# A change to a kernel

A Trainium2 kernel in raw Bass. Each change is traced through the code before it is run; then its result is given, and at the end why.

## The inputs

From the reference program:

~~~python
kernel_name = 'mk_macaron_d1_jaxref_r8_34c978'
_drawn_inputs = setup_inputs
def setup_inputs(seed: int=0):
    np.random.seed(seed)
    _w = jnp.asarray
    def _L0_attn_setup():
        import jax, jax.numpy as jnp
        import numpy as np
        D_MODEL = 128
        THRESH = 0.01
        key = jax.random.key(seed)
        kx, kw = jax.random.split(key)
        x = jax.random.normal(kx, (4, 256, D_MODEL), dtype=jnp.float32)
        W = jax.random.normal(kw, (D_MODEL, D_MODEL), dtype=jnp.float32) / np.sqrt(D_MODEL)
        return {'x': x, 'W': W}
    _L0_attn_in = _L0_attn_setup()
    def _L0_ffn_setup():
        import jax, jax.numpy as jnp
        import numpy as np
        B, S, D, H, E, K = (4, 256, 128, 512, 4, 2)
        key = jax.random.key(seed)
        ks = jax.random.split(key, 7)
        s1 = 1.0 / np.sqrt(D)
        s2 = 1.0 / np.sqrt(H)
        return {'x': jax.random.normal(ks[0], (B, S, D), jnp.float32), 'w1': jax.random.uniform(ks[1], (E, D, H), jnp.float32, -s1, s1), 'b1': jax.random.uniform(ks[2], (E, H), jnp.float32, -s1, s1), 'w2': jax.random.uniform(ks[3], (E, H, D), jnp.float32, -s2, s2), 'b2': jax.random.uniform(ks[4], (E, D), jnp.float32, -s2, s2), 'wr': jax.random.uniform(ks[5], (D, E), jnp.float32, -s1, s1), 'br': jax.random.uniform(ks[6], (E,), jnp.float32, -s1, s1)}
    _L0_ffn_in = _L0_ffn_setup()
    _d = {'L0_attn_x': _L0_attn_in['x'], 'L0_attn_W': _L0_attn_in['W'], 'L0_ffn_w1': _L0_ffn_in['w1'], 'L0_ffn_b1': _L0_ffn_in['b1'], 'L0_ffn_w2': _L0_ffn_in['w2'], 'L0_ffn_b2': _L0_ffn_in['b2'], 'L0_ffn_wr': _L0_ffn_in['wr'], 'L0_ffn_br': _L0_ffn_in['br']}
    _x0 = _d['L0_attn_x']
    _d['L0_attn_x'] = jax.random.normal(jax.random.fold_in(jax.random.key(seed), 1), (2, 1024, 128), dtype=_x0.dtype)
    del _x0
    return _d
def setup_inputs(seed=0):
    import zlib
    import numpy as np
    out = dict(_drawn_inputs(seed))
    spreads = {}
    factors = {'L0_attn_W': 200.0, 'L0_ffn_br': 2.893}
    for name, (base, spread) in spreads.items():
        noise = np.random.default_rng([zlib.crc32(name.encode()), seed]).standard_normal(out[name].shape)
        drawn = base * np.exp(spread * noise) if base else spread * noise
        out[name] = jnp.asarray(drawn.astype(out[name].dtype))
    for name, factor in factors.items():
        out[name] = (out[name] * factor).astype(out[name].dtype)
    return out
~~~

## The kernel

This version passes the check below. Parts that the changes do not touch are left out, as marked.

~~~python
from contextlib import ExitStack
import concourse.bass as bass
from concourse import mybir
F32 = mybir.dt.float32
F32R = mybir.dt.float32r
ALU = mybir.AluOpType
ACT = mybir.ActivationFunctionType
AX = mybir.AxisListType
P = 128
TOP_K = 2
THRESH = 0.01
LN_EPS = 1e-5
SUM_EPS = 1e-9
LAG = 3
NBUF = 4
CT = 4
def wait(engine, semaphore, count):
    if not isinstance(count, int) or count > 0:
        engine.wait_ge(semaphore, count)
def build(nc, x, W, w1, b1, w2, b2, wr, br, out):
    B, T, D = x.shape
    E, _, H = w1.shape
    assert D == P and T % (CT * P) == 0 and H % P == 0
    N = B * T
    CH = CT * P
    NCH = N // CH
    NT = N // P
    TB = T // P
    QB = T // CH
    HT = H // P
    K = E * HT
    TILES = NCH * K
    SCALE = float(D) ** -0.5
    assert K % NBUF == 0 and K == 16 and E == 4 and QB == 2 and NCH == 4
    GATE_STEP = [3, 7, 10, 12]
    BACK_STEP = 5
    XT_STEP, LOGIT_STEP, LOGIT_T_STEP = 6, 10, 12
    GATE_T_STEP = 1
    ATT_T_STEP = 14
    ROUTER_OPS = 14
    with ExitStack() as ctx:
        def sb(name, shape, dt=F32):
            return ctx.enter_context(nc.sbuf_tensor(name, shape, dt))
        def sem(name):
            return ctx.enter_context(nc.semaphore(name))
        X = sb("X", [P, NT, D])
        w1_raw = sb("w1_raw", [P, E, H])
        w1_hi, w1_lo = sb("w1_hi", [P, E, H], F32R), sb("w1_lo", [P, E, H], F32R)
        w2_raw = sb("w2_raw", [P, K, D])
# ... lines 50 to 54 left out
        gelu_b1 = sb("gelu_b1", [P, K])
# ... lines 56 to 58 left out
        ident = sb("ident", [P, P])
        before = sb("before", [P, E, E])
        gate_sel = sb("gate_sel", [2 * E, E, P], F32R)
        c_exp = sb("c_exp", [P, E])
        c_neg = sb("c_neg", [P, E])
        c_sum = sb("c_sum", [P, 1])
        y_shift = sb("y_shift", [P, E])
# ... lines 66 to 70 left out
        aT_hi, aT_lo = sb("aT_hi", [P, N], F32R), sb("aT_lo", [P, N], F32R)
# ... lines 72 to 101 left out
        h_hi, h_lo = sb("h_hi", [P, NBUF, CH], F32R), sb("h_lo", [P, NBUF, CH], F32R)
        y_sum = sb("y_sum", [P, CH])
        y_gated = sb("y_gated", [P, 2, CH])
        expS = sb("expS", [P, 2, T])
        kept = sb("kept", [P, 2 * CT, T])
        keptT_hi, keptT_lo = sb("keptT_hi", [P, 3, CH], F32R), sb("keptT_lo", [P, 3, CH], F32R)
        Z = sb("Z", [P, NT])
        Z_thresh = sb("Z_thresh", [P, NT])
        kept_sum = sb("kept_sum", [P, NT])
        inv_Z, vac, den, inv_den = (sb(n, [P, CT]) for n in ("inv_Z", "vac", "den", "inv_den"))
        attT = sb("attT", [P, CH])
        h_ps = ctx.enter_context(nc.psum_tensor("h_ps", [P, 4, CH], F32))
        y_ps = ctx.enter_context(nc.psum_tensor("y_ps", [P, 2, CH], F32))
        prep_ps = ctx.enter_context(nc.psum_tensor("prep_ps", [P, CH], F32))
        side_ps = ctx.enter_context(nc.psum_tensor("side_ps", [P, CH], F32))
# ... lines 117 to 121 left out
        wr_zero, wr_hi_done, wr_done, pool_const = (sem(n) for n in ("wr_zero", "wr_hi_done", "wr_done", "pool_const"))
        w1_hi_done, w2_hi_done, w1_lo0_done, w_lo_done = (
            sem(n) for n in ("w1_hi_done", "w2_hi_done", "w1_lo0_done", "w_lo_done"))
        bias_ps, bias_col_done, gelu_b1_done, c_ps, c_step = (
            sem(n) for n in ("bias_ps", "bias_col_done", "gelu_b1_done", "c_ps", "c_step"))
        w_sum_done, w_sum_ps, w_sum_all_done = (sem(n) for n in ("w_sum_done", "w_sum_ps", "w_sum_all_done"))
        xT_ps, xT_hi_done, xT_lo_done = sem("xT_ps"), sem("xT_hi_done"), sem("xT_lo_done")
        logit_ps, logit_rows_done, logitT_ps = sem("logit_ps"), sem("logit_rows_done"), sem("logitT_ps")
        router, tanh_done = sem("router"), sem("tanh_done")
        gateT_ps, gate_rows_done = sem("gateT_ps"), sem("gate_rows_done")
# ... lines 132 to 134 left out
            sem(n) for n in ("h_up", "h_gelu", "h_hi_done", "h_lo_done", "h_used"))
        aT_ps, aT_hi_done, aT_lo_done, aN_hi_done = (sem(n) for n in ("aT_ps", "aT_hi_done", "aT_lo_done", "aN_hi_done"))
        aN_lo_done = sem("aN_lo_done")
        score_ps, exp_done, thresh_done, kept_done = (sem(n) for n in ("score_ps", "exp_done", "thresh_done", "kept_done"))
        keptT_ps, keptT_hi_done, keptT_lo_done, keptT_used = (
            sem(n) for n in ("keptT_ps", "keptT_hi_done", "keptT_lo_done", "keptT_used"))
        attT_done, att_back, att_small, att_vac, att_out = (
# ... lines 142 to 145 left out
        def chunk(buf, c):
            return buf[:, bass.ds(c * CH, CH)]
        def x_tiles(c):
            return X[:, bass.ds(c * CT, CT), :]
# ... lines 150 to 174 left out
        def _(pe):
            mm, transpose = nc.tensor.matmul, nc.tensor.transpose
            def three_passes(ps, s_hi, s_lo, m_hi, m_lo, start=True, stop=True):
                mm(ps, s_lo, m_hi, start=start, stop=False)
                mm(ps, s_hi, m_lo, start=False, stop=False)
                return mm(ps, s_hi, m_hi, start=False, stop=stop)
            def up(ph, c, k):
                C = ph * NCH + c
                e, j = k // HT, k % HT
                if k == 0:
                    pe.wait_ge(xT_lo_done, C + 1)
                if isinstance(c, int) and C == 0 and j == 0:
                    pe.wait_ge(w1_hi_done, e + 1)
                    if e == 0:
                        pe.wait_ge(w1_lo0_done, 1)
                    else:
                        pe.wait_ge(w_lo_done, 2 * e)
                wait(pe, h_gelu, C * K + k - NBUF + 1)
                cols = slice(j * P, (j + 1) * P)
                three_passes(h_ps[:, k % NBUF, :], w1_hi[:, e, cols], w1_lo[:, e, cols],
                             chunk(xT_hi, c), chunk(xT_lo, c)).then_inc(h_up, 1)
            def down(ph, c, k):
                C = ph * NCH + c
                e, j = k // HT, k % HT
                if j == 0:
                    wait(pe, gated, C * E + e - 1)
                    if isinstance(c, int) and C == 0:
                        pe.wait_ge(w2_hi_done, e + 1)
                        pe.wait_ge(w_lo_done, 2 * e + 1)
                pe.wait_ge(h_lo_done, C * K + k + 1)
                last = three_passes(y_ps[:, e % 2, :], w2_hi[:, k, :], w2_lo[:, k, :],
                                    h_hi[:, k % NBUF, :], h_lo[:, k % NBUF, :],
                                    start=(j == 0), stop=(j == HT - 1))
                last.then_inc(h_used, 1)
            def normed_T(norm, C, ps, done):
                pe.wait_ge(norm.y_done, C + 1)
                for t in range(CT):
                    last = transpose(ps[:, t * P:(t + 1) * P], norm.y[:, t, :], ident[:])
                last.then_inc(done, 1)
# ... lines 214 to 222 left out
            def logits_T(C):
                for t in range(CT):
                    last = transpose(prep_ps[:, t * 2 * E:(t + 1) * 2 * E],
                                     logit_rows[:, t * P:(t + 1) * P], ident[0:2 * E, 0:2 * E])
                last.then_inc(logitT_ps, 1)
            def gates_T(C):
                pe.wait_ge(router, ROUTER_OPS * (C + 1))
                for t in range(CT):
                    last = transpose(prep_ps[0:2 * E, t * P:(t + 1) * P], gate_parts[:, t, :], ident[:])
                last.then_inc(gateT_ps, 1)
            def gate_broadcast(C, e, att_waits):
                if e == 0:
                    pe.wait_ge(gate_rows_done, C + 1)
                    if att_waits is not None:
                        wait(pe, aT_lo_done, att_waits)
                elif e == 1:
                    wait(pe, resid_done, C)
                wait(pe, gate_all_done, C * E + e)
                mm(side_ps[:], gate_sel[:, e, :], gate_rows[:], start=True, stop=True).then_inc(gate_all_ps, 1)
            def back(C, last_of_phase=False):
                pe.wait_ge(y_sum_done, (E - 1) * (C + 1))
                pe.wait_ge(gate_all_done, E * (C + 1) + (0 if last_of_phase else 1))
                for t in range(CT):
                    last = transpose(side_ps[:, t * P:(t + 1) * P], y_sum[:, t * P:(t + 1) * P], ident[:])
                last.then_inc(back_ps, 1)
            def ffn_chunk(ph, c, first=False, last=False):
                C = ph * NCH + c
                for k in range(K):
                    if k == LOGIT_T_STEP and not last:
                        pe.wait_ge(logit_rows_done, C + 2)
                    if k + LAG < K:
                        up(ph, c, k + LAG)
                    elif not last:
                        up(ph, c + 1, k + LAG - K)
                    if k == GATE_T_STEP:
                        if ph == 1 and first:
                            pe.wait_ge(att_out, NCH)
                        gates_T(C)
                    if k in GATE_STEP:
                        e = GATE_STEP.index(k)
                        gate_broadcast(C, e, (C - 1 if ph == 0 else NCH))
                    if k == BACK_STEP and not first:
                        back(C - 1)
                    if not last:
                        if k == XT_STEP:
                            x_T(C + 1)
                        if k == LOGIT_STEP:
                            router_logits(c + 1, C + 1)
                        if k == LOGIT_T_STEP:
                            logits_T(C + 1)
                    if k == ATT_T_STEP and ph == 0 and not first:
                        pe.wait_ge(gate_all_done, E * (C + 1))
                        normed_T(att_norm, C - 1, side_ps, aT_ps)
                    down(ph, c, k)
            def ffn(ph):
                ffn_chunk(ph, 0, first=True)
                with pe.Fori(1, NCH - 1) as c:
                    ffn_chunk(ph, c)
                ffn_chunk(ph, NCH - 1, last=True)
            pe.wait_ge(ident_done, 1)
            pe.wait_ge(bias_in, 32)
            transpose(side_ps[:, 0:K + E], bias_rows[:], ident[0:K + E, 0:K + E]).then_inc(bias_ps, 1)
            x_T(0)
            up(0, 0, 0)
            router_logits(0, 0)
            up(0, 0, 1)
            pe.wait_ge(logit_rows_done, 1)
            logits_T(0)
            up(0, 0, 2)
            pe.wait_ge(gelu_b1_done, 1)
            pe.wait_ge(bias_col_done, 1)
            for e in range(E):
                pe.wait_ge(w2_in[e], 16)
                for j in range(HT):
                    last = mm(side_ps[:, e:e + 1], w2_raw[:, e * HT + j, :], gelu_b1[:, e * HT + j:e * HT + j + 1],
                              start=(j == 0), stop=(j == HT - 1))
            last.then_inc(c_ps, 1)
            pe.wait_ge(c_step, 1)
            ffn(0)
            def scores(s, half):
                b = s // TB
                c = b * QB + half
                if half == 0:
                    wait(pe, exp_done, s - 1)
                    if s % TB == 0:
                        pe.wait_ge(aT_lo_done, (b + 1) * QB)
                tile = slice(s * P, (s + 1) * P)
                last = three_passes(h_ps[:, 2 * (s % 2) + half, :], aT_hi[:, tile], aT_lo[:, tile],
                                    chunk(aT_hi, c), chunk(aT_lo, c))
                if half == QB - 1:
                    last.then_inc(score_ps, 1)
            def kept_T(u):
                q, j = u // TB, u % TB
                if j == 0:
                    pe.wait_ge(kept_done, CT * (q + 1))
                if u == 0:
                    pe.wait_ge(gated, E * NCH)
                wait(pe, keptT_lo_done, u - 1)
                for t in range(CT):
                    last = transpose(y_ps[:, u % 2, t * P:(t + 1) * P],
                                     kept[:, (q * CT + t) % (2 * CT), j * P:(j + 1) * P], ident[:])
                last.then_inc(keptT_ps, 1)
            def attend(u):
                q, j = u // TB, u % TB
                tile = (q // QB) * TB + j
                if j == 0:
                    wait(pe, attT_done, q)
                    if q == 0:
                        pe.wait_ge(resid_done, NCH)
                        pe.wait_ge(aN_lo_done, QB)
                        pe.wait_ge(w_sum_all_done, 1)
                    if q == QB:
                        pe.wait_ge(aN_lo_done, NCH)
                pe.wait_ge(keptT_lo_done, u + 1)
                three_passes(side_ps[:], aN_hi[:, tile, :], aN_lo[:, tile, :],
                             keptT_hi[:, u % 3, :], keptT_lo[:, u % 3, :],
                             start=(j == 0), stop=(j == TB - 1)).then_inc(keptT_used, 1)
            def attend_back(q):
                pe.wait_ge(attT_done, q + 1)
                for t in range(CT):
                    last = transpose(prep_ps[:, t * P:(t + 1) * P], attT[:, t * P:(t + 1) * P], ident[:])
                last.then_inc(att_back, 1)
            for s in range(NT + 7):
                u = 2 * (s - CT - 1)
                if 0 <= u < NCH * TB:
                    kept_T(u)
                if s < NT:
                    scores(s, 0)
                if 0 <= u - 1 < NCH * TB:
                    attend(u - 1)
                if 0 <= u + 1 < NCH * TB:
                    kept_T(u + 1)
                if s < NT:
                    scores(s, 1)
                if 0 <= u < NCH * TB:
                    attend(u)
                if s == 1:
                    back(NCH - 1, last_of_phase=True)
                if s == 3:
                    pe.wait_ge(w_sum_done, 1)
                    pe.wait_ge(resid_done, NCH)
                    mm(side_ps[:, 0:D], w_sum[:].to_broadcast([P, P]), ident[:], start=True,
                       stop=True).then_inc(w_sum_ps, 1)
                if s == 5:
                    normed_T(att_norm, NCH - 1, prep_ps, aT_ps)
                if s >= 10 and (s - 10) % CT == 0 and (s - 10) // CT < NCH:
                    q = (s - 10) // CT
                    if q == 0:
                        pe.wait_ge(aT_lo_done, NCH)
                    if q == 2:
                        pe.wait_ge(router, ROUTER_OPS * NCH + 2)
                    attend_back(q)
                if s == 15:
                    pe.wait_ge(att_out, 2)
                    x_T(NCH)
                if s == 16:
                    router_logits(0, NCH)
                if s == 17:
                    pe.wait_ge(logit_rows_done, NCH + 1)
                    logits_T(NCH)
            pe.wait_ge(exp_done, NT)
            pe.wait_ge(keptT_lo_done, NCH * TB)
            pe.wait_ge(attT_done, NCH)
            for k in range(LAG):
# ... lines 387 to 390 left out
        def _(act):
            def copy(dst, src):
                return nc.scalar.activation(dst, src, ACT.Copy)
            def gelu(C, k):
                e = k // HT
                act.wait_ge(h_up, C * K + k + 1)
                wait(act, h_lo_done, C * K + k - NBUF + 1)
                nc.scalar.activation(h_full[:, k % NBUF, :], h_ps[:, k % NBUF, :], ACT.Gelu,
                                     bias=b1_col[:, k:k + 1]).then_inc(h_gelu, 1)
            def hi(C, k):
                act.wait_ge(h_gelu, C * K + k + 1)
                wait(act, h_used, C * K + k - NBUF + 1)
                copy(h_hi[:, k % NBUF, :], h_full[:, k % NBUF, :]).then_inc(h_hi_done, 1)
            def x_hi(c, C):
                act.wait_ge(xT_ps, C + 1)
                copy(chunk(xT_hi, c), prep_ps[:]).then_inc(xT_hi_done, 1)
            def a_hi(c, ps):
                act.wait_ge(aT_ps, c + 1)
                copy(chunk(aT_hi, c), ps[:]).then_inc(aT_hi_done, 1)
            def logit_copy(C):
                act.wait_ge(logit_ps, C + 1)
                copy(logit_rows[:], prep_ps[0:2 * E, :]).then_inc(logit_rows_done, 1)
            def tanh(C):
                act.wait_ge(router, ROUTER_OPS * C + 11)
                nc.scalar.activation(tanh_out[:], tanh_in[:], ACT.Tanh).then_inc(tanh_done, 1)
# ... lines 416 to 423 left out
            def w_split_hi(e, w):
                if w == 1:
                    act.wait_ge(w1_in[e], 16)
                    copy(w1_hi[:, e, :], w1_raw[:, e, :]).then_inc(w1_hi_done, 1)
                else:
                    act.wait_ge(w2_in[e], 16)
                    tiles = slice(e * HT, (e + 1) * HT)
                    copy(w2_hi[:, tiles, :], w2_raw[:, tiles, :]).then_inc(w2_hi_done, 1)
            def ffn_chunk(ph, c, first=False, last=False):
                C = ph * NCH + c
                for k in range(K):
                    if k == GATE_T_STEP + 1:
                        gate_row_copy(C)
                    if k - 1 in GATE_STEP:
                        gate_copy(C, GATE_STEP.index(k - 1))
                    if not last:
                        if k == XT_STEP + 1:
                            x_hi(c + 1, C + 1)
                        if k == LOGIT_STEP + 1:
                            logit_copy(C + 1)
                    if k == ATT_T_STEP + 1 and ph == 0 and not first:
                        a_hi(c - 1, side_ps)
                    if k + LAG < K:
                        gelu(C, k + LAG)
                    elif not last:
                        gelu(C + 1, k + LAG - K)
                    if k + LAG - 1 < K:
                        hi(C, k + LAG - 1)
                    elif not last:
                        hi(C + 1, k + LAG - 1 - K)
                    if k == LOGIT_T_STEP + 3 and not last:
                        tanh(C + 1)
                    if ph == 0 and first and k in (0, 2, 4, 6, 8):
                        w_split_hi(*[(1, 2), (2, 1), (2, 2), (3, 1), (3, 2)][k // 2])
            def ffn(ph):
                ffn_chunk(ph, 0, first=True)
                with act.Fori(1, NCH - 1) as c:
                    ffn_chunk(ph, c)
                ffn_chunk(ph, NCH - 1, last=True)
            def ffn_start(C):
                gelu(C, 0)
                gelu(C, 1)
                hi(C, 0)
                gelu(C, 2)
                hi(C, 1)
# ... lines 469 to 471 left out
            x_hi(0, 0)
            act.wait_ge(bias_col_done, 1)
            gelu(0, 0)
            w_split_hi(0, 2)
            logit_copy(0)
            gelu(0, 1)
            hi(0, 0)
            w_split_hi(1, 1)
            gelu(0, 2)
            hi(0, 1)
            tanh(0)
            ffn(0)
            def exp(s):
                act.wait_ge(score_ps, s + 1)
                wait(act, kept_done, s - 1)
                nc.scalar.activation(expS[:, s % 2, :],
                                     h_ps[:, 2 * (s % 2):2 * (s % 2) + 2, :].rearrange("p a n -> p (a n)"),
                                     ACT.Exp, scale=SCALE, accum_out=Z[:, s:s + 1]).then_inc(exp_done, 1)
            def kept_hi(u):
                act.wait_ge(keptT_ps, u + 1)
                wait(act, keptT_used, u - 2)
                copy(keptT_hi[:, u % 3, :], y_ps[:, u % 2, :]).then_inc(keptT_hi_done, 1)
            for s in range(NT + 7):
                u = 2 * (s - CT - 1)
                for v in (u, u + 1):
                    if 0 <= v < NCH * TB:
                        kept_hi(v)
                if s >= 9 and (s - 9) % CT == 0 and (s - 9) // CT < NCH:
                    q = (s - 9) // CT
                    act.wait_ge(keptT_used, TB * (q + 1))
                    wait(act, att_back, q)
                    copy(attT[:], side_ps[:]).then_inc(attT_done, 1)
                if s < NT:
                    exp(s)
                if s == 6:
                    a_hi(NCH - 1, prep_ps)
                if s == 15:
                    x_hi(0, NCH)
                if s == 16:
                    logit_copy(NCH)
                if s == 18:
                    tanh(NCH)
            ffn_start(NCH)
            ffn(1)
        @block.gpsimd
        def _(pool):
            gp = nc.gpsimd
            def rstd(norm, C):
                pool.wait_ge(norm.var_done, C + 1)
                gp.tensor_tensor(norm.var_eps[:], norm.mean_var[:, :, 1], eps[:], ALU.add).then_inc(norm.eps_done, 1)
                pool.wait_ge(norm.eps_done, C + 1)
                gp.tensor_tensor(norm.rstd[:], norm.var_eps[:], neg_half[:], ALU.pow).then_inc(norm.rstd_done, 1)
# ... lines 524 to 540 left out
            def ffn_chunk(ph, c, first=False, last=False):
                C = ph * NCH + c
                att = ph == 0 and not first
                if not first:
                    add_expert(C - 1, E - 1)
                if not last:
                    rstd(ffn_norm, C + 1)
                if ph == 0 and first:
                    for e, w in ((1, 2), (2, 1), (2, 2), (3, 1), (3, 2)):
                        w_split_lo(e, w)
                if att:
                    rstd(att_norm, C - 1)
                add_expert(C, 1)
                if att:
                    a_natural_lo(c - 1)
                add_expert(C, 2)
            def ffn(ph):
                ffn_chunk(ph, 0, first=True)
                with pool.Fori(1, NCH - 1) as c:
                    ffn_chunk(ph, c)
                ffn_chunk(ph, NCH - 1, last=True)
                add_expert(ph * NCH + NCH - 1, E - 1)
# ... lines 563 to 582 left out
        def _(dve):
            ve = nc.vector
            def norm_stats(norm, c):
                for t in range(CT):
                    last = ve.bn_stats(norm.stats[:, t, :], X[:, c * CT + t, :])
                last.then_inc(norm.stats_done, 1)
            def norm_var(norm):
                for t in range(CT):
                    last = ve.bn_aggr(norm.mean_var[:, t, :], norm.stats[:, t, :])
                last.then_inc(norm.var_done, 1)
            def normalise(norm, c, C):
                dve.wait_ge(norm.rstd_done, C + 1)
                for t in range(CT):
                    last = ve.tensor_scalar(norm.y[:, t, :], X[:, c * CT + t, :], norm.mean_var[:, t, 0:1],
                                            norm.rstd[:, t:t + 1], ALU.subtract, ALU.mult)
                last.then_inc(norm.y_done, 1)
            def x_lo(c, C):
                dve.wait_ge(xT_hi_done, C + 1)
                ve.tensor_tensor(chunk(xT_lo, c), prep_ps[:], chunk(xT_hi, c), ALU.subtract).then_inc(xT_lo_done, 1)
            def a_natural_hi(c):
                dve.wait_ge(att_norm.y_done, c + 1)
                ve.tensor_copy(aN_hi[:, bass.ds(c * CT, CT), :], att_norm.y[:]).then_inc(aN_hi_done, 1)
            def a_lo(c, ps):
                dve.wait_ge(aT_hi_done, c + 1)
                ve.tensor_tensor(chunk(aT_lo, c), ps[:], chunk(aT_hi, c), ALU.subtract).then_inc(aT_lo_done, 1)
# ... lines 608 to 649 left out
            def lo(C, k):
                dve.wait_ge(h_hi_done, C * K + k + 1)
                wait(dve, h_used, C * K + k - NBUF + 1)
                b = k % NBUF
                ve.tensor_tensor(h_lo[:, b, :], h_full[:, b, :], h_hi[:, b, :], ALU.subtract).then_inc(h_lo_done, 1)
            def gate(C, e):
                dve.wait_ge(h_used, C * K + (e + 1) * HT)
                dve.wait_ge(gate_all_done, C * E + e + 1)
                if e == 0:
                    wait(dve, back_ps, C)
                if e == E - 1:
                    dve.wait_ge(y_sum_done, C * (E - 1) + E - 3)
                dst = y_sum[:] if e == 0 else y_gated[:, e % 2, :]
                mul = ve.scalar_tensor_tensor(out=dst, in0=y_ps[:, e % 2, :], scalar=y_shift[:, e:e + 1],
                                              in1=gate_all[:, e % 2, :], op0=ALU.add, op1=ALU.mult)
                mul.then_inc(gated, 1)
            def residual(c, C):
                dve.wait_ge(back_ps, C + 1)
                ve.scalar_tensor_tensor(out=x_tiles(c), in0=side_ps[:].rearrange("p (t d) -> p t d", t=CT),
                                        scalar=0.25, in1=x_tiles(c), op0=ALU.mult, op1=ALU.add).then_inc(resid_done, 1)
            def ffn_chunk(ph, c, first=False, last=False):
                C = ph * NCH + c
                att = ph == 0 and not first
                for k in range(K):
                    if k == 0 and not first:
                        gate(C - 1, E - 1)
                    if k == 0:
                        router_gates(C)
                    if k == 0 and first and ph == 0:
                        for later in range(1, NCH):
                            dve.wait_ge(x_in[later], 16)
                    if k == 1 and not last:
                        dve.wait_ge(ffn_norm.stats_done, C + 2)
                    if k > HT and k % HT == 1:
                        gate(C, k // HT - 1)
                    if k == 6 and not first:
                        residual(c - 1, C - 1)
                    if k == 6 and att:
                        dve.wait_ge(resid_done, C)
                    if k == 7 and att:
                        dve.wait_ge(att_norm.stats_done, C)
                    if k == 8 and not last:
                        x_lo(c + 1, C + 1)
                    if k == 11 and att:
                        a_natural_hi(c - 1)
                    if k == 15 and att:
                        a_lo(c - 1, side_ps)
                    if k + LAG - 1 < K:
                        lo(C, k + LAG - 1)
                    elif not last:
                        lo(C + 1, k + LAG - 1 - K)
                    if k == 0 and not last:
                        norm_stats(ffn_norm, c + 1)
                    if k == 1 and not last:
                        norm_var(ffn_norm)
                    if k == 4 and not last:
                        wait(dve, xT_ps, C + 1)
                        normalise(ffn_norm, c + 1, C + 1)
                    if k == 6 and att:
                        norm_stats(att_norm, c - 1)
                    if k == 7 and att:
                        norm_var(att_norm)
                    if k == 10 and att:
                        wait(dve, aT_ps, C - 1)
                        wait(dve, aN_lo_done, C - 1)
                        normalise(att_norm, c - 1, C - 1)
                    if k == 12 and not last:
                        router_rank(C + 1)
                    if k == 13 and not last:
                        router_choice(C + 1)
            def ffn(ph):
                ffn_chunk(ph, 0, first=True)
                with dve.Fori(1, NCH - 1) as c:
                    ffn_chunk(ph, c)
                ffn_chunk(ph, NCH - 1, last=True)
# ... lines 725 to 755 left out
            ve.tensor_tensor(c_neg[:], b2_col, c_exp[:], ALU.subtract).then_inc(c_step, 1)
            dve.wait_ge(c_step, 3)
            ve.tensor_scalar(y_shift[:], c_neg[:], c_sum[:], None, ALU.add).then_inc(c_step, 1)
            dve.wait_ge(W_in, 16)
            ve.tensor_reduce(w_sum[:], W_raw[:], AX.X, ALU.add).then_inc(w_sum_done, 1)
            dve.wait_ge(c_step, 4)
            ffn(0)
            def threshold(s):
                dve.wait_ge(exp_done, s + 1)
                ve.tensor_scalar(Z_thresh[:, s:s + 1], Z[:, s:s + 1], THRESH, None, ALU.mult).then_inc(thresh_done, 1)
            def keep(s):
                dve.wait_ge(thresh_done, s + 1)
                q = s // CT
                wait(dve, keptT_ps, TB * (q - 1))
                ve.scalar_tensor_tensor(out=kept[:, s % (2 * CT), :], in0=expS[:, s % 2, :],
                                        scalar=Z_thresh[:, s:s + 1], in1=expS[:, s % 2, :], op0=ALU.is_ge,
                                        op1=ALU.mult, accum_out=kept_sum[:, s:s + 1]).then_inc(kept_done, 1)
            def kept_lo(u):
                dve.wait_ge(keptT_hi_done, u + 1)
                wait(dve, keptT_used, u - 2)
                ve.tensor_tensor(keptT_lo[:, u % 3, :], y_ps[:, u % 2, :], keptT_hi[:, u % 3, :],
                                 ALU.subtract).then_inc(keptT_lo_done, 1)
            def attention_sums(q):
                rows = slice(q * CT, (q + 1) * CT)
                dve.wait_ge(kept_done, CT * (q + 1))
                n = 4 * q
                ve.reciprocal(inv_Z[:], Z[:, rows]).then_inc(att_small, 1)
                ve.tensor_tensor(vac[:], Z[:, rows], kept_sum[:, rows], ALU.subtract).then_inc(att_small, 1)
                ve.scalar_tensor_tensor(out=den[:], in0=Z[:, rows], scalar=SUM_EPS, in1=kept_sum[:, rows],
                                        op0=ALU.mult, op1=ALU.add).then_inc(att_small, 1)
                dve.wait_ge(att_small, n + 3)
                ve.tensor_tensor(vac[:], vac[:], inv_Z[:], ALU.mult)
                ve.reciprocal(inv_den[:], den[:]).then_inc(att_small, 1)
                dve.wait_ge(att_small, n + 4)
            def attention_out(q):
                for t in range(CT):
                    xt = X[:, q * CT + t, :]
                    last = ve.scalar_tensor_tensor(out=xt, in0=w_sum_all[:], scalar=vac[:, t:t + 1], in1=xt,
                                                   op0=ALU.mult, op1=ALU.add)
                last.then_inc(att_vac, 1)
                dve.wait_ge(att_vac, q + 1)
                dve.wait_ge(att_back, q + 1)
                for t in range(CT):
                    xt = X[:, q * CT + t, :]
                    last = ve.scalar_tensor_tensor(out=xt, in0=prep_ps[:, t * P:(t + 1) * P], scalar=inv_den[:, t:t + 1],
                                                   in1=xt, op0=ALU.mult, op1=ALU.add)
                last.then_inc(att_out, 1)
            for s in range(NT + 7):
                u = 2 * (s - CT - 1)
                if s == 0:
                    gate(NCH - 1, E - 1)
                if s == 2:
                    residual(NCH - 1, NCH - 1)
                    dve.wait_ge(resid_done, NCH)
                    norm_stats(att_norm, NCH - 1)
                    dve.wait_ge(att_norm.stats_done, NCH)
                    norm_var(att_norm)
                if s == 4:
                    dve.wait_ge(aT_ps, NCH - 1)
                    dve.wait_ge(aN_lo_done, NCH - 1)
                    normalise(att_norm, NCH - 1, NCH - 1)
                    a_natural_hi(NCH - 1)
                    dve.wait_ge(w_sum_ps, 1)
                    ve.tensor_scalar(w_sum_all[:], side_ps[:, 0:D], 0.01, None, ALU.mult).then_inc(w_sum_all_done, 1)
                if 1 <= s <= NT:
                    threshold(s - 1)
                if 0 <= u < NCH * TB:
                    kept_lo(u)
                if 1 <= s <= NT:
                    keep(s - 1)
                if 0 <= u + 1 < NCH * TB:
                    kept_lo(u + 1)
                if s == 6:
                    a_lo(NCH - 1, prep_ps)
                if s == 11:
                    dve.wait_ge(att_out, 1)
                    norm_stats(ffn_norm, 0)
                    dve.wait_ge(ffn_norm.stats_done, NCH + 1)
# ... lines 834 to 842 left out
                if s >= 10 and (s - 10) % CT == 0 and (s - 10) // CT < NCH:
                    q = (s - 10) // CT
                    attention_sums(q)
                    attention_out(q)
            dve.wait_ge(att_out, NCH)
            lo(NCH, 0)
            lo(NCH, 1)
            ffn(1)
            gate(2 * NCH - 1, E - 1)
            residual(NCH - 1, 2 * NCH - 1)
_INS = ['L0_attn_x', 'L0_attn_W', 'L0_ffn_w1', 'L0_ffn_b1', 'L0_ffn_w2', 'L0_ffn_b2', 'L0_ffn_wr', 'L0_ffn_br']
def kernel(**inputs):
# ... lines 855 to 860 left out
    for name in _INS:
        a = _np.ascontiguousarray(inputs[name])
        arrays[f"in_{name}"] = a
        args.append(nc.dram_tensor(f"in_{name}", a.shape, _mybir.dt.from_np(a.dtype), kind="ExternalInput").ap())
    shape = inputs['L0_attn_x'].shape
    args.append(nc.dram_tensor("out_0", shape, _mybir.dt.float32, kind="ExternalOutput").ap())
# ... lines 867 to 870 left out
~~~

## The check

Each version is built for the chip and then run in the instruction-level simulator with its race detector on. The run must end, and the outputs must be finite and agree with the reference within bounds. A version can fail by a data race, a semaphore race, a deadlock, NaN or inf, wrong values, a read of memory that it has not written, or a refusal by the build. The simulator fills memory that was never written with NaN and refuses most reads of bytes that still belong to an earlier tile.

## Change 1, to the kernel above

~~~diff
--- before.py
+++ after.py
@@ -34,8 +34,10 @@
     assert K % NBUF == 0 and K == 16 and E == 4 and QB == 2 and NCH == 4
     GATE_STEP = [3, 7, 10, 12]
     BACK_STEP = 5
-    XT_STEP, LOGIT_STEP, LOGIT_T_STEP = 6, 10, 12
+    XT_STEP, LOGIT_STEP, LOGIT_T_STEP = 7, 10, 12
     GATE_T_STEP = 1
+    EARLY = 3
+    EARLY_STEPS = range(4, 4 + 2 * EARLY * 2, 2)
     ATT_T_STEP = 14
     ROUTER_OPS = 14
     with ExitStack() as ctx:
@@ -59,6 +61,7 @@
         ident = sb("ident", [P, P])
         before = sb("before", [P, E, E])
         gate_sel = sb("gate_sel", [2 * E, E, P], F32R)
+        c_row = sb("c_row", [1, E * D])
         c_exp = sb("c_exp", [P, E])
         c_neg = sb("c_neg", [P, E])
         c_sum = sb("c_sum", [P, 1])
@@ -102,9 +105,10 @@
         h_hi, h_lo = sb("h_hi", [P, NBUF, CH], F32R), sb("h_lo", [P, NBUF, CH], F32R)
         y_sum = sb("y_sum", [P, CH])
         y_gated = sb("y_gated", [P, 2, CH])
-        expS = sb("expS", [P, 2, T])
+        expS = sb("expS", [P, EARLY, T])
         kept = sb("kept", [P, 2 * CT, T])
-        keptT_hi, keptT_lo = sb("keptT_hi", [P, 3, CH], F32R), sb("keptT_lo", [P, 3, CH], F32R)
+        keptT_hi, keptT_lo = h_hi, h_lo
+        Z_half = sb("Z_half", [P, EARLY, 2])
         Z = sb("Z", [P, NT])
         Z_thresh = sb("Z_thresh", [P, NT])
         kept_sum = sb("kept_sum", [P, NT])
@@ -122,8 +126,8 @@
         wr_zero, wr_hi_done, wr_done, pool_const = (sem(n) for n in ("wr_zero", "wr_hi_done", "wr_done", "pool_const"))
         w1_hi_done, w2_hi_done, w1_lo0_done, w_lo_done = (
             sem(n) for n in ("w1_hi_done", "w2_hi_done", "w1_lo0_done", "w_lo_done"))
-        bias_ps, bias_col_done, gelu_b1_done, c_ps, c_step = (
-            sem(n) for n in ("bias_ps", "bias_col_done", "gelu_b1_done", "c_ps", "c_step"))
+        bias_ps, bias_col_done, gelu_b1_done, c_row_ps, c_row_done, c_ps, c_step = (
+            sem(n) for n in ("bias_ps", "bias_col_done", "gelu_b1_done", "c_row_ps", "c_row_done", "c_ps", "c_step"))
         w_sum_done, w_sum_ps, w_sum_all_done = (sem(n) for n in ("w_sum_done", "w_sum_ps", "w_sum_all_done"))
         xT_ps, xT_hi_done, xT_lo_done = sem("xT_ps"), sem("xT_hi_done"), sem("xT_lo_done")
         logit_ps, logit_rows_done, logitT_ps = sem("logit_ps"), sem("logit_rows_done"), sem("logitT_ps")
@@ -135,6 +139,8 @@
             sem(n) for n in ("h_up", "h_gelu", "h_hi_done", "h_lo_done", "h_used"))
         aT_ps, aT_hi_done, aT_lo_done, aN_hi_done = (sem(n) for n in ("aT_ps", "aT_hi_done", "aT_lo_done", "aN_hi_done"))
         aN_lo_done = sem("aN_lo_done")
+        early_score_ps, early_exp_done = sem("early_score_ps"), sem("early_exp_done")
+        early_Z_done = sem("early_Z_done")
         score_ps, exp_done, thresh_done, kept_done = (sem(n) for n in ("score_ps", "exp_done", "thresh_done", "kept_done"))
         keptT_ps, keptT_hi_done, keptT_lo_done, keptT_used = (
             sem(n) for n in ("keptT_ps", "keptT_hi_done", "keptT_lo_done", "keptT_used"))
@@ -245,19 +251,26 @@
                 for t in range(CT):
                     last = transpose(side_ps[:, t * P:(t + 1) * P], y_sum[:, t * P:(t + 1) * P], ident[:])
                 last.then_inc(back_ps, 1)
+            def early_scores(n):
+                s, half = n // 2, n % 2
+                if n == 0:
+                    pe.wait_ge(gate_rows_done, NCH)
+                    pe.wait_ge(aT_lo_done, QB)
+                wait(pe, early_exp_done, n)
+                tile = slice(s * P, (s + 1) * P)
+                three_passes(prep_ps[:], aT_hi[:, tile], aT_lo[:, tile],
+                             chunk(aT_hi, half), chunk(aT_lo, half)).then_inc(early_score_ps, 1)
             def ffn_chunk(ph, c, first=False, last=False):
                 C = ph * NCH + c
                 for k in range(K):
+                    if ph == 0 and last and k in EARLY_STEPS:
+                        early_scores(EARLY_STEPS.index(k))
                     if k == LOGIT_T_STEP and not last:
                         pe.wait_ge(logit_rows_done, C + 2)
                     if k + LAG < K:
                         up(ph, c, k + LAG)
                     elif not last:
                         up(ph, c + 1, k + LAG - K)
-                    if k == GATE_T_STEP:
-                        if ph == 1 and first:
-                            pe.wait_ge(att_out, NCH)
-                        gates_T(C)
                     if k in GATE_STEP:
                         e = GATE_STEP.index(k)
                         gate_broadcast(C, e, (C - 1 if ph == 0 else NCH))
@@ -274,6 +287,10 @@
                         pe.wait_ge(gate_all_done, E * (C + 1))
                         normed_T(att_norm, C - 1, side_ps, aT_ps)
                     down(ph, c, k)
+                    if k == GATE_T_STEP:
+                        if ph == 1 and first:
+                            pe.wait_ge(att_out, NCH)
+                        gates_T(C)
             def ffn(ph):
                 ffn_chunk(ph, 0, first=True)
                 with pe.Fori(1, NCH - 1) as c:
@@ -288,14 +305,18 @@
             up(0, 0, 1)
             pe.wait_ge(logit_rows_done, 1)
             logits_T(0)
-            up(0, 0, 2)
             pe.wait_ge(gelu_b1_done, 1)
             pe.wait_ge(bias_col_done, 1)
             for e in range(E):
                 pe.wait_ge(w2_in[e], 16)
                 for j in range(HT):
-                    last = mm(side_ps[:, e:e + 1], w2_raw[:, e * HT + j, :], gelu_b1[:, e * HT + j:e * HT + j + 1],
-                              start=(j == 0), stop=(j == HT - 1))
+                    last = mm(side_ps[0:1, e * D:(e + 1) * D], gelu_b1[:, e * HT + j:e * HT + j + 1],
+                              w2_raw[:, e * HT + j, :], start=(j == 0), stop=(j == HT - 1))
+            last.then_inc(c_row_ps, 1)
+            up(0, 0, 2)
+            pe.wait_ge(c_row_done, 1)
+            for e in range(E):
+                last = transpose(side_ps[:, e:e + 1], c_row[:, e * D:(e + 1) * D], ident[0:1, 0:1])
             last.then_inc(c_ps, 1)
             pe.wait_ge(c_step, 1)
             ffn(0)
@@ -303,7 +324,7 @@
                 b = s // TB
                 c = b * QB + half
                 if half == 0:
-                    wait(pe, exp_done, s - 1)
+                    wait(pe, exp_done, s - 1 - EARLY)
                     if s % TB == 0:
                         pe.wait_ge(aT_lo_done, (b + 1) * QB)
                 tile = slice(s * P, (s + 1) * P)
@@ -335,35 +356,35 @@
                         pe.wait_ge(aN_lo_done, NCH)
                 pe.wait_ge(keptT_lo_done, u + 1)
                 three_passes(side_ps[:], aN_hi[:, tile, :], aN_lo[:, tile, :],
-                             keptT_hi[:, u % 3, :], keptT_lo[:, u % 3, :],
+                             keptT_hi[:, u % NBUF, :], keptT_lo[:, u % NBUF, :],
                              start=(j == 0), stop=(j == TB - 1)).then_inc(keptT_used, 1)
             def attend_back(q):
                 pe.wait_ge(attT_done, q + 1)
                 for t in range(CT):
                     last = transpose(prep_ps[:, t * P:(t + 1) * P], attT[:, t * P:(t + 1) * P], ident[:])
                 last.then_inc(att_back, 1)
-            for s in range(NT + 7):
+            for s in range(EARLY, NT + 7):
                 u = 2 * (s - CT - 1)
                 if 0 <= u < NCH * TB:
                     kept_T(u)
                 if s < NT:
                     scores(s, 0)
-                if 0 <= u - 1 < NCH * TB:
-                    attend(u - 1)
+                if 0 <= u - 2 < NCH * TB:
+                    attend(u - 2)
                 if 0 <= u + 1 < NCH * TB:
                     kept_T(u + 1)
                 if s < NT:
                     scores(s, 1)
-                if 0 <= u < NCH * TB:
-                    attend(u)
-                if s == 1:
+                if 0 <= u - 1 < NCH * TB:
+                    attend(u - 1)
+                if s == 3:
                     back(NCH - 1, last_of_phase=True)
-                if s == 3:
+                if s == 4:
                     pe.wait_ge(w_sum_done, 1)
                     pe.wait_ge(resid_done, NCH)
                     mm(side_ps[:, 0:D], w_sum[:].to_broadcast([P, P]), ident[:], start=True,
                        stop=True).then_inc(w_sum_ps, 1)
-                if s == 5:
+                if s == 6:
                     normed_T(att_norm, NCH - 1, prep_ps, aT_ps)
                 if s >= 10 and (s - 10) % CT == 0 and (s - 10) // CT < NCH:
                     q = (s - 10) // CT
@@ -380,7 +401,7 @@
                 if s == 17:
                     pe.wait_ge(logit_rows_done, NCH + 1)
                     logits_T(NCH)
-            pe.wait_ge(exp_done, NT)
+            pe.wait_ge(exp_done, NT - EARLY)
             pe.wait_ge(keptT_lo_done, NCH * TB)
             pe.wait_ge(attT_done, NCH)
             for k in range(LAG):
@@ -429,6 +450,11 @@
                     act.wait_ge(w2_in[e], 16)
                     tiles = slice(e * HT, (e + 1) * HT)
                     copy(w2_hi[:, tiles, :], w2_raw[:, tiles, :]).then_inc(w2_hi_done, 1)
+            def early_exp(n):
+                s, half = n // 2, n % 2
+                act.wait_ge(early_score_ps, n + 1)
+                nc.scalar.activation(expS[:, s, half * CH:(half + 1) * CH], prep_ps[:], ACT.Exp, scale=SCALE,
+                                     accum_out=Z_half[:, s, half:half + 1]).then_inc(early_exp_done, 1)
             def ffn_chunk(ph, c, first=False, last=False):
                 C = ph * NCH + c
                 for k in range(K):
@@ -443,6 +469,8 @@
                             logit_copy(C + 1)
                     if k == ATT_T_STEP + 1 and ph == 0 and not first:
                         a_hi(c - 1, side_ps)
+                    if ph == 0 and last and k - 1 in EARLY_STEPS:
+                        early_exp(EARLY_STEPS.index(k - 1))
                     if k + LAG < K:
                         gelu(C, k + LAG)
                     elif not last:
@@ -477,33 +505,36 @@
             gelu(0, 1)
             hi(0, 0)
             w_split_hi(1, 1)
+            hi(0, 1)
+            act.wait_ge(c_row_ps, 1)
+            copy(c_row[:], side_ps[0:1, :]).then_inc(c_row_done, 1)
             gelu(0, 2)
-            hi(0, 1)
             tanh(0)
             ffn(0)
             def exp(s):
-                act.wait_ge(score_ps, s + 1)
-                wait(act, kept_done, s - 1)
-                nc.scalar.activation(expS[:, s % 2, :],
+                act.wait_ge(score_ps, s + 1 - EARLY)
+                wait(act, kept_done, s - EARLY + 1)
+                nc.scalar.activation(expS[:, s % EARLY, :],
                                      h_ps[:, 2 * (s % 2):2 * (s % 2) + 2, :].rearrange("p a n -> p (a n)"),
                                      ACT.Exp, scale=SCALE, accum_out=Z[:, s:s + 1]).then_inc(exp_done, 1)
             def kept_hi(u):
                 act.wait_ge(keptT_ps, u + 1)
-                wait(act, keptT_used, u - 2)
-                copy(keptT_hi[:, u % 3, :], y_ps[:, u % 2, :]).then_inc(keptT_hi_done, 1)
-            for s in range(NT + 7):
+                wait(act, keptT_used, u - NBUF + 1)
+                copy(keptT_hi[:, u % NBUF, :], y_ps[:, u % 2, :]).then_inc(keptT_hi_done, 1)
+            for s in range(EARLY, NT + 7):
                 u = 2 * (s - CT - 1)
-                for v in (u, u + 1):
-                    if 0 <= v < NCH * TB:
-                        kept_hi(v)
-                if s >= 9 and (s - 9) % CT == 0 and (s - 9) // CT < NCH:
-                    q = (s - 9) // CT
+                if 0 <= u < NCH * TB:
+                    kept_hi(u)
+                if s >= 10 and (s - 10) % CT == 0 and (s - 10) // CT < NCH:
+                    q = (s - 10) // CT
                     act.wait_ge(keptT_used, TB * (q + 1))
                     wait(act, att_back, q)
                     copy(attT[:], side_ps[:]).then_inc(attT_done, 1)
+                if 0 <= u + 1 < NCH * TB:
+                    kept_hi(u + 1)
                 if s < NT:
                     exp(s)
-                if s == 6:
+                if s == 7:
                     a_hi(NCH - 1, prep_ps)
                 if s == 15:
                     x_hi(0, NCH)
@@ -511,6 +542,7 @@
                     logit_copy(NCH)
                 if s == 18:
                     tanh(NCH)
+            act.wait_ge(keptT_used, NCH * TB)
             ffn_start(NCH)
             ffn(1)
         @block.gpsimd
@@ -667,6 +699,21 @@
                 dve.wait_ge(back_ps, C + 1)
                 ve.scalar_tensor_tensor(out=x_tiles(c), in0=side_ps[:].rearrange("p (t d) -> p t d", t=CT),
                                         scalar=0.25, in1=x_tiles(c), op0=ALU.mult, op1=ALU.add).then_inc(resid_done, 1)
+            def threshold(s):
+                if s < EARLY:
+                    dve.wait_ge(early_exp_done, 2 * s + 2)
+                    ve.tensor_tensor(Z[:, s:s + 1], Z_half[:, s, 0:1], Z_half[:, s, 1:2], ALU.add).then_inc(early_Z_done, 1)
+                    dve.wait_ge(early_Z_done, s + 1)
+                else:
+                    dve.wait_ge(exp_done, s + 1 - EARLY)
+                ve.tensor_scalar(Z_thresh[:, s:s + 1], Z[:, s:s + 1], THRESH, None, ALU.mult).then_inc(thresh_done, 1)
+            def keep(s):
+                dve.wait_ge(thresh_done, s + 1)
+                q = s // CT
+                wait(dve, keptT_ps, TB * (q - 1))
+                ve.scalar_tensor_tensor(out=kept[:, s % (2 * CT), :], in0=expS[:, s % EARLY, :],
+                                        scalar=Z_thresh[:, s:s + 1], in1=expS[:, s % EARLY, :], op0=ALU.is_ge,
+                                        op1=ALU.mult, accum_out=kept_sum[:, s:s + 1]).then_inc(kept_done, 1)
             def ffn_chunk(ph, c, first=False, last=False):
                 C = ph * NCH + c
                 att = ph == 0 and not first
@@ -688,12 +735,16 @@
                         dve.wait_ge(resid_done, C)
                     if k == 7 and att:
                         dve.wait_ge(att_norm.stats_done, C)
-                    if k == 8 and not last:
+                    if k == 9 and not last:
                         x_lo(c + 1, C + 1)
                     if k == 11 and att:
                         a_natural_hi(c - 1)
                     if k == 15 and att:
                         a_lo(c - 1, side_ps)
+                    if ph == 0 and last and k - 3 in EARLY_STEPS[1::2]:
+                        n = EARLY_STEPS.index(k - 3) // 2
+                        threshold(n)
+                        keep(n)
                     if k + LAG - 1 < K:
                         lo(C, k + LAG - 1)
                     elif not last:
@@ -760,20 +811,10 @@
             ve.tensor_reduce(w_sum[:], W_raw[:], AX.X, ALU.add).then_inc(w_sum_done, 1)
             dve.wait_ge(c_step, 4)
             ffn(0)
-            def threshold(s):
-                dve.wait_ge(exp_done, s + 1)
-                ve.tensor_scalar(Z_thresh[:, s:s + 1], Z[:, s:s + 1], THRESH, None, ALU.mult).then_inc(thresh_done, 1)
-            def keep(s):
-                dve.wait_ge(thresh_done, s + 1)
-                q = s // CT
-                wait(dve, keptT_ps, TB * (q - 1))
-                ve.scalar_tensor_tensor(out=kept[:, s % (2 * CT), :], in0=expS[:, s % 2, :],
-                                        scalar=Z_thresh[:, s:s + 1], in1=expS[:, s % 2, :], op0=ALU.is_ge,
-                                        op1=ALU.mult, accum_out=kept_sum[:, s:s + 1]).then_inc(kept_done, 1)
             def kept_lo(u):
                 dve.wait_ge(keptT_hi_done, u + 1)
-                wait(dve, keptT_used, u - 2)
-                ve.tensor_tensor(keptT_lo[:, u % 3, :], y_ps[:, u % 2, :], keptT_hi[:, u % 3, :],
+                wait(dve, keptT_used, u - NBUF + 1)
+                ve.tensor_tensor(keptT_lo[:, u % NBUF, :], y_ps[:, u % 2, :], keptT_hi[:, u % NBUF, :],
                                  ALU.subtract).then_inc(keptT_lo_done, 1)
             def attention_sums(q):
                 rows = slice(q * CT, (q + 1) * CT)
@@ -800,32 +841,34 @@
                     last = ve.scalar_tensor_tensor(out=xt, in0=prep_ps[:, t * P:(t + 1) * P], scalar=inv_den[:, t:t + 1],
                                                    in1=xt, op0=ALU.mult, op1=ALU.add)
                 last.then_inc(att_out, 1)
-            for s in range(NT + 7):
+            for s in range(EARLY, NT + 7):
                 u = 2 * (s - CT - 1)
-                if s == 0:
+                if s == EARLY:
                     gate(NCH - 1, E - 1)
-                if s == 2:
+                    threshold(EARLY - 1)
+                    keep(EARLY - 1)
+                if s == 4:
                     residual(NCH - 1, NCH - 1)
                     dve.wait_ge(resid_done, NCH)
                     norm_stats(att_norm, NCH - 1)
                     dve.wait_ge(att_norm.stats_done, NCH)
                     norm_var(att_norm)
-                if s == 4:
+                if s == 6:
                     dve.wait_ge(aT_ps, NCH - 1)
                     dve.wait_ge(aN_lo_done, NCH - 1)
                     normalise(att_norm, NCH - 1, NCH - 1)
                     a_natural_hi(NCH - 1)
                     dve.wait_ge(w_sum_ps, 1)
                     ve.tensor_scalar(w_sum_all[:], side_ps[:, 0:D], 0.01, None, ALU.mult).then_inc(w_sum_all_done, 1)
-                if 1 <= s <= NT:
+                if EARLY < s <= NT:
                     threshold(s - 1)
                 if 0 <= u < NCH * TB:
                     kept_lo(u)
-                if 1 <= s <= NT:
+                if EARLY < s <= NT:
                     keep(s - 1)
                 if 0 <= u + 1 < NCH * TB:
                     kept_lo(u + 1)
-                if s == 6:
+                if s == 7:
                     a_lo(NCH - 1, prep_ps)
                 if s == 11:
                     dve.wait_ge(att_out, 1)
@@ -845,6 +888,7 @@
                     attention_sums(q)
                     attention_out(q)
             dve.wait_ge(att_out, NCH)
+            dve.wait_ge(keptT_used, NCH * TB)
             lo(NCH, 0)
             lo(NCH, 1)
             ffn(1)
~~~

### Trace

1. Hunks in order.
 - XT_STEP 6→7; EARLY=3; EARLY_STEPS=range(4,16,2), i.e. 4,6,8,10,12,14.
 - New SBUF c_row [1,512]; expS 2→3 slots; keptT_hi/lo become aliases of h_hi/h_lo (4 slots); new Z_half.
 - New semaphores: c_row_ps, c_row_done, early_score_ps, early_exp_done, early_Z_done.
 - PE: early_scores into prep_ps; gates_T moved behind down(1); c computed as a row in side_ps and transposed back; attention loop starts at s=3, attend lags one more trip, and back, w_sum and normed_T move.
 - ACT: early_exp, prologue order, exp and kept_hi counts, attT at s=10+4q, a_hi at s=7, a wait before ffn_start.
 - DVE: threshold/keep moved up with an early branch; x_lo at k=9; shifted attention steps; a wait on keptT_used.

2. Space and banks. expS grows by 4 KiB and c_row adds 2 KiB per partition; the separate keptT pair, 2·3·512·4 = 12 KiB, goes. SBUF use falls. PSUM stays at 4+2+1+1 = 8 banks.

3. Bias row. `mm(side_ps[0:1, e * D:(e + 1) * D], gelu_b1[...], w2_raw[...])` has a [128,1] stationary and a [128,128] moving operand, giving [1,128]. Does e=1's start damage e=0? The Trainium skill's PSUM page says a first_mm clears bits, not data, and group e=0 is finished by then. All 4·128 = 512 columns are written before `copy(c_row[:], side_ps[0:1, :])`, which waits on c_row_ps. The transposes back wait on c_row_done; in [1,128], identity [1,1], out [128,1]: legal, and column e holds the same c[d,e] as before. The earlier reader of side_ps is covered by the bias_col_done wait.

4. Prologue cycle? PE needs logit_rows_done, gelu_b1_done and w2_in, then issues the row matmuls, then up(0,0,2), then waits on c_row_done. ACT before the c_row copy does gelu 0 and 1, hi 0 and 1, and logit_copy; none needs up 2. gelu(0,2) follows the copy and up 2 precedes the wait. The gelu_b1 producer and the DVE prologue are in omitted lines, as are load_w2 and router_logits; no guess is made. Every printed ACT prologue line lies on the same side as before or earlier, so no cycle shows.

5. down(1) needs lo(1), issued before the chunk's body (in the prologue for phase 0's first chunk, at the previous chunk's k=15, or after the loop for phase 1's first). ACT's gate_row_copy at k=2 then gets gateT_ps. In phase 1, `pe.wait_ge(att_out, NCH)` still precedes the write to prep_ps, and down(4,0) is safe in y_ps because PE has waited for keptT_lo_done 32.

6. x_T at k=7. prep_ps's gate rows are read by ACT; gate_broadcast e=0 at k=3 waits on gate_rows_done C+1, earlier on PE. ACT x_hi is at k=8, DVE x_lo at k=9 behind gate(C,1), which needs down(7) and gate_copy 1 at ACT k=8. PE's use at k=10 follows all of these, so no cycle. x_T's own waits are not printed.

7. Early scores, C=3. n=0 at k=4 waits gate_rows_done 4 and aT_lo_done 2; a_lo(0) and a_lo(1) ran in chunks 1 and 2. n=1 at k=6 waits early_exp_done 1, issued at ACT k=5; n=5 at k=14 waits for 5, issued at ACT k=13. ACT k=13 itself needs gate_copy 3, whose broadcast is at PE k=12, and earlier gelus whose ups are older. No cycle. prep_ps is therefore rewritten only after each read, and no other prep_ps user runs in the last chunk after gates_T and its gate_row_copy.

8. Early thresholds. EARLY_STEPS[1::2] = 6,10,14, so k=9 gives n=0, k=13 gives n=1, and 17 is never reached. Is n=2 lost? `threshold(EARLY - 1)` and `keep(EARLY - 1)` at s=3 supply it. threshold(0) waits early_exp_done 2 (ACT k=7), threshold(1) waits 4 (ACT k=11). Z is guarded by early_Z_done s+1 and Z_thresh by thresh_done, so the VectorE same-engine stale read that the skill warns of is waited out. DVE k=9 blocks only lo(11) and later, which ACT k=7 and PE k=6 do not need.

9. h_ps in attention. s=3 writes banks 2,3 and s=4 banks 0,1. down(15) waited for h_lo_done 64, which implies every gelu read. s=5 waits exp_done 1 = exp(3); in general s−4 increments mean exp(s−2) is done. The last wait is exp_done 13, and exp runs for s=3..15: 13 times. The score_ps count s−2 matches. expS slot s%3 reuse needs keep(s−3): count s−2, as written; exp(5) needs 3, given by keep(2) at DVE s=3.

10. Aliased keptT. First write: kept_hi(0) waits on kept_T(0), which waits gated 16; gate(3,3) waited for h_used 64, so all readers of h_hi/h_lo are done. Slot u%4 reuse: keptT_used u−3 means attend(u−4) is complete. Trip s=7, u=4: kept_hi(4) needs attend(0) and kept_hi(5) needs attend(1), both at PE s=6. On return to phase 1, both ACT and DVE wait keptT_used 32 before hi and lo. Closed.

11. Steps 3 to 8, side_ps and prep_ps. back at PE s=3 needs y_sum_done 12, fed by gate at DVE s=3. Residual at DVE s=4 needs that back; PE's w_sum matmul at s=4 waits resid_done 4. kept_T(0) at s=5 needs kept_done 4: keep(3) at DVE s=4, from exp(3). attend(0) at PE s=6 waits w_sum_all_done, set at DVE s=6 after normalise, which needs aT_ps 3, rstd and w_sum_ps from s=4; none is at PE s=6 or later. Could normed_T(3) into prep_ps at s=6 overtake early_exp(5)? kept_done 4 follows threshold(2), which waited early_exp_done 6; PE waited on it at s=5. a_hi and a_lo at s=7 feed aT_lo_done 4, needed by scores(8). rstd's att call for chunk 3 and a_natural_lo's body are omitted and unchanged.

12. Tail of attention. s=10, u=10: attT q=0 waits keptT_used 8 = attend(7), PE s=9. attend(8) then waits attT_done 1; kept_hi(10) before the copy needs keptT_used 7, also from s=9. kept_hi(11), after the copy, needs 8. q=1,2 repeat at s=14,18. At s=21, u=32, attend(30) and attend(31) run; at s=22 ACT copies q=3 and PE's attend_back(3) follows. DVE s=11's att_out 1 comes from s=10, and PE s=15's att_out 2 from s=14. All 32 attends happen.

13. Weighing. No fault survives. The riskiest new access is the kept parts landing in h_hi/h_lo, closed by `pe.wait_ge(gated, E * NCH)` on entry and the two `keptT_used, NCH * TB` waits on exit; the residual doubt is in omitted prologue lines. The forecast is a pass.

Verdict before the run: it passes the check (chance of passing: 87 in 100).

### Result

The version passed the check.

## Why change 1 passed

A near version deadlocked:

~~~text
DeadlockException: Deadlock detected!
simulate(): machine quiescent with 41 timeline(s) still parked — deadlock:
  core 0 I-2269: parked on SemWait { wait: SyncWait { sync_type: semaphore, id: 182, ant_name: Some("keptT_ps"), wait_mode: sem_ge_imm, wait_value: Some(8), wait_reg: None }, receive_overhead_ns: 4 }
  core 0 I-2942: parked on SemWait { wait: SyncWait { sync_type: semaphore, id: 101, ant_name: Some("ffn_var_done"), wait_mode: sem_ge_imm, wait_value: Some(5), wait_reg: None }, receive_overhead_ns: 35 }
[cut]
~~~

From that version to this one:

~~~diff
--- before.py
+++ after.py
@@ -385,5 +385,5 @@
                     mm(side_ps[:, 0:D], w_sum[:].to_broadcast([P, P]), ident[:], start=True,
                        stop=True).then_inc(w_sum_ps, 1)
-                if s == 7:
+                if s == 6:
                     normed_T(att_norm, NCH - 1, prep_ps, aT_ps)
                 if s >= 10 and (s - 10) % CT == 0 and (s - 10) // CT < NCH:
@@ -535,5 +535,5 @@
                 if s < NT:
                     exp(s)
-                if s == 8:
+                if s == 7:
                     a_hi(NCH - 1, prep_ps)
                 if s == 15:
@@ -869,5 +869,5 @@
                 if 0 <= u + 1 < NCH * TB:
                     kept_lo(u + 1)
-                if s == 8:
+                if s == 7:
                     a_lo(NCH - 1, prep_ps)
                 if s == 11:
~~~

The delicate place is the last chunk's aT split. `scores(8, 0)` waits `pe.wait_ge(aT_lo_done, (b + 1) * QB)`, which is 4, and stands on PE before `kept_T(7)`, where u = 6. So ACT's `a_hi(NCH - 1, prep_ps)` and DVE's `a_lo(NCH - 1, prep_ps)` must not stand behind work on kept tile 7. At `s == 7` the last work they follow is `kept_hi(5)` and `exp(7)` on ACT and `kept_lo(5)` on DVE, whose PE producers are issued by the end of trip 7, before that wait.

In the near version both stood at `s == 8`. ACT then reaches `kept_hi(7)` first, which waits keptT_ps 8, the value in the message. `kept_T(7)` is held behind `scores(8, 0)`, which needs `a_lo`. DVE's `a_lo` also follows `kept_lo(7)`, so either late placement closes the cycle.

normed_T at the end of PE trip 7 would still precede `scores(8, 0)`, so that move alone makes no cycle (not run). The parked ffn_var_done 5 is likely Pool's `rstd` for chunk 4, downstream. The message names no engine; DVE's `keep(8)` also waits keptT_ps 8, but it stands a trip later, behind `kept_lo(7)`, so ACT's `kept_hi(7)` is the owner. The rule comes from the code's per-engine program order and the message.

On a chip. No chip run of this version is shown, and a pass in the simulator leaves that open.

The trace in hindsight. Step 11 reached the deciding place: "a_hi and a_lo at s=7 feed aT_lo_done 4, needed by scores(8)". That is true, but it did not set them against `kept_hi` and `kept_lo` in their trips, so the margin of one trip went unseen; step 13 ranked the h_hi/h_lo alias as the riskiest instead.

Step 4 is false in "lies on the same side as before or earlier": `gelu(0, 2)` stood before `hi(0, 1)` and now follows it and the c_row copy. Its conclusion holds, since `up(0, 0, 2)` precedes PE's c_row_done wait.

Step 1 is false in "attend lags one more trip": `attend(u - 2)` and `attend(u - 1)` replace `attend(u - 1)` and `attend(u)`, a lag of one tile, so only the even tiles move to the next trip. Steps 10 to 12 use the right trips.

Steps 3, 4, 6 and 11 rest partly on left-out lines. The pass settles, for the simulator, the doubts about the prologue and x_T.

To carry over. When a software-pipelined step moves by a trip, list what stands before it on each in-order engine in that trip. Check that none of it needs an instruction queued behind the wait which the moved step must satisfy.
